# A change to a kernel

A Trainium2 kernel in raw Bass. Each change is traced through the code before it is run; then its result is given, and at the end why.

## The inputs

From the reference program:

~~~python
kernel_name = 'mk_gnn_preln_d1_gnn_r64_4a9130'
~~~

The reference program's inputs, by name, type and shape:

~~~text
x: float32 [50000, 256]
src: int32 [12500]
dst: int32 [12500]
edge_type_2: int32 [12500]
edge_weight: float32 [12500]
L0_gnn_W_src: float32 [256, 256]
L0_gnn_W_dst: float32 [256, 256]
L0_gnn_att_src: float32 [2, 8, 32]
L0_gnn_att_dst: float32 [2, 8, 32]
L0_gnn_bias: float32 [256]
L0_gnn_ln1_g: float32 [256]
L0_gnn_ln1_b: float32 [256]
L0_gnn_ln2_g: float32 [256]
L0_gnn_ln2_b: float32 [256]
L0_gnn_ffn_W1: float32 [1024, 256]
L0_gnn_ffn_b1: float32 [1024]
L0_gnn_ffn_W2: float32 [256, 1024]
L0_gnn_ffn_b2: float32 [256]
~~~

## The kernel

This version passes the check below. Parts that the changes do not touch are left out, as marked.

~~~python
from contextlib import ExitStack
import numpy as np
import concourse.bass as bass
from concourse import mybir
F32 = mybir.dt.float32
F32R = mybir.dt.float32r
I32 = mybir.dt.int32
ALU = mybir.AluOpType
ACT = mybir.ActivationFunctionType
AX = mybir.AxisListType.X
P = 128
TG = 4
GR = TG * P
HEADS = 8
BLOCKS = P // HEADS
EPS = 1e-5
BIG = 1e30
NODES = 50000
class Step:
    def __init__(self, k, off, turn=2):
        self.k, self.off, self.turn = k, off, turn
    def __add__(self, d):
        return Step(self.k, self.off + d, self.turn)
    def __sub__(self, d):
        return Step(self.k, self.off - d, self.turn)
    @property
    def n(self):
        return self.turn * self.k + self.off
    def before(self, bufs):
        return (self.turn // bufs) * self.k + self.off // bufs
    @property
    def half(self):
        return self.before(2)
    @property
    def par(self):
        return self.off % 2
    def exists(self, count):
        return not isinstance(self.n, int) or 0 <= self.n < count
def chunks(j):
    return [Step(j.k, 2 * j.off + q, 2 * j.turn) for q in range(2)]
def wait_count(eng, sem, count):
    if not (isinstance(count, int) and count <= 0):
        eng.wait_ge(sem, count)
AB = 4
LAG = 2
XB = 4
RB = 4
MB = 4
SB = 20
SBN = 6
RO = 4
ENDS_KEPT = 4
SPLITS = 9
NB = 4
TURN_AT = (1, 8)
PLACE_AT = range(4, 49, 3)
RSTD_AT = (len(PLACE_AT) + 8, len(PLACE_AT) + 18, len(PLACE_AT) + 58)
STATS2_AT = 12
RELU2_AT = 26
def steps(eng, body, first, last, lo, hi, turn=2):
    for s in range(first, lo):
        body(Step(0, s, turn))
    if hi > lo:
        with eng.Fori(lo // turn, hi // turn) as k:
            for s in range(turn):
                body(Step(k, s, turn))
    for s in range(max(lo, hi), last):
        body(Step(0, s, turn))
def build(nc, x, ends_cols, next_cols, type_cols, weight_cols, dst_line, w_src_t, w_dst_t,
          att_src, att_dst, bias, g1, b1, g2, b2, g1_cols, b1_cols, w1_t, ffn_b1_cols, w2_t, ffn_b2, out):
    NROWS, D = x.shape
    NT = NODES // P + 1
    NG = (NT + TG - 1) // TG
    NR = NT * P
    NCH = next_cols.shape[1]
    EP = NCH * P
    BW = EP // BLOCKS
    NPAIR = NCH // 2
    C = D // HEADS
    KC = D // P
    F = w1_t.shape[1]
    MF = F // P
    SC = 2 * HEADS
    WV = D + 2 * SC
    EMPTY = EP
    SQ = 32
    QS = P // SQ
    NQ = GR // SQ
    assert D == KC * P and NODES < NR <= NROWS and NCH % 2 == 0 and NCH < P and EP % BLOCKS == 0 and NPAIR > max(RELU2_AT, PLACE_AT[-1]) and NCH > RSTD_AT[2] and D == 2 * P and QS * KC * SQ == D
    sums = nc.dram_tensor("sums", (EP + P, D), F32, kind="Internal").ap()
    row_of = [nc.dram_tensor(f"row_of_{i}", (NROWS + P, 1), I32, kind="Internal").ap() for i in range(RB)]
    msgs = nc.dram_tensor("msgs", (EP, D), F32, kind="Internal").ap()
    line = nc.dram_tensor("line", (EP + 2, 1), I32, kind="Internal").ap()
    s_src = nc.dram_tensor("s_src", (EP, 1), I32, kind="Internal").ap()
    s_type = nc.dram_tensor("s_type", (EP, 1), I32, kind="Internal").ap()
    s_weight = nc.dram_tensor("s_weight", (EP, 1), I32, kind="Internal").ap()
    h_rows = [nc.dram_tensor(f"h_rows_{i}", (GR, D), F32, kind="Internal").ap() for i in range(2)]
    z_rows = [nc.dram_tensor(f"z_rows_{i}", (GR, D), F32, kind="Internal").ap() for i in range(2)]
# ... lines 99 to 101 left out
    with ExitStack() as ctx:
        def sb(name, shape, dt=F32):
            return ctx.enter_context(nc.sbuf_tensor(name, shape, dt))
        def sem(name):
            return ctx.enter_context(nc.semaphore(name))
# ... lines 107 to 114 left out
        minus_half = sb("minus_half", [P, 2 * TG])
        node_rows = sb("node_rows", [P, NT], I32)
        xt = [sb(f"xt_{n}", [P, KC, GR], F32R) for n in ("hi", "lo")]
        zt = [sb(f"zt_{n}", [P, 2, KC, GR], F32R) for n in ("hi", "lo")]
# ... lines 119 to 131 left out
        ARENA = 23552
        arena = sb("arena", [P, ARENA])
# ... lines 134 to 165 left out
        starts_here, whole, fin_keep, gin_keep = (part([NCH]) for _ in range(4))
# ... lines 167 to 183 left out
        prob = part([2 * HEADS, P])
        rec_out = arena[:, records_at:records_at + 2 * RO * D].rearrange("p (a b) -> p a b", a=2 * RO)
        assert 2 * RO * D <= 2 * HEADS * P
        fix_ends = prob[:, 0:4, :].rearrange("p (a h) e -> p a (h e)", a=2)
        fix_rec = prob[:, 4:6, :].rearrange("p h e -> p (h e)")
        other_rows = prob[:, 6:2 * HEADS, :].rearrange("p h e -> p (h e)")[:, 0:(RB - 1) * NT].bitcast(I32).rearrange("p (b t) -> p b t", b=RB - 1)
        edge_p, own_p = prob[:, 0:HEADS, :], prob[:, HEADS:2 * HEADS, :]
        distance, eq = part([4, P]), part([4, P])
# ... lines 192 to 221 left out
        def pb(name):
            return ctx.enter_context(nc.psum_tensor(name, [P, 2, 512], F32))
        ps_t, ps_x, ps_f, ps_a = pb("ps_t"), pb("ps_x"), pb("ps_f"), pb("ps_a")
        (weights_in, rows_in, cols_in, consts, setup_step, hidden_in, hidden_pe, hidden_made, proj_hi_ready, weights_split, line_in,
# ... lines 226 to 228 left out
         scan_step, ends_ready, ends_turned, carry_ready, carry_turned, diff_ready, exp_ready, sums_ready, sums_carried, coef_ready, coef_turned, coef_out,
         vals_ready, line_turned, distance_made, eq_ready, agg_done, rec_made, fix_in, fix_step, fix_pe, fix_made, fix_stored, target_ready, target_step, node_rows_set,
         sp_gate, pool_gate, dve_gate, node_rows_in,
         n_stats, n_prepared, n_pow, n_scaled, nh_ready, nt_turned, nt_hi, nt_lo, lifted,
         y_made, y_stats, y_prepared, y_pow, y_scaled, z_ready, zt_turned, zt_hi, zt_lo,
# ... lines 234 to 240 left out
         scan_step ends_ready ends_turned carry_ready carry_turned diff_ready exp_ready sums_ready sums_carried coef_ready coef_turned coef_out
         vals_ready line_turned distance_made eq_ready agg_done rec_made fix_in fix_step fix_pe fix_made fix_stored target_ready target_step node_rows_set
         sp_gate pool_gate dve_gate node_rows_in
         n_stats n_prepared n_pow n_scaled nh_ready nt_turned nt_hi nt_lo lifted
         y_made y_stats y_prepared y_pow y_scaled z_ready zt_turned zt_hi zt_lo
# ... lines 246 to 248 left out
        def sem_pair(name):
            return [sem(f"{name}_{i}") for i in range(2)]
        rec_in, stored = (sem_pair(n) for n in ("rec_in", "stored"))
        msg_stored = [sem(f"msg_stored_{i}") for i in range(MB)]
        agg_stored = [sem(f"agg_stored_{i}") for i in range(RO)]
        x_in = [sem(f"x_in_{i}") for i in range(NB)]
        rows_stored = [sem(f"rows_stored_{i}") for i in range(RB)]
        gathered = [sem(f"gathered_{i}") for i in range(XB)]
        msg_loaded = [sem(f"msg_loaded_{i}") for i in range(SB // 2)]
        def wide(a, dims):
            return a.to_broadcast(dims)
        def records_stored(eng):
            for i in range(RO):
                eng.wait_ge(agg_stored[i], 16 * ((NPAIR + RO - 1 - i) // RO))
        def loaded(j):
            b = j.off % SB
            return msg_soon[:, 2 * b:2 * b + 2, :] if b < SBN else msg_late[:, 2 * (b - SBN):2 * (b - SBN) + 2, :]
        def load_ends(eng, c):
            to = 2 * (NPAIR - ENDS_KEPT)
            eng.dma_start(fix_ends[c:to:2, :, :], sums[0:EP].rearrange("(j p c) d -> c j p d", p=P, c=2)[c][0:NPAIR - ENDS_KEPT, 0:P:P - 1, :]).then_inc(fix_in, 16)
        def by_quarter(a):
            return a.rearrange("p (q b f) -> p q b f", q=QS, b=KC)
        def by_half(a):
            return a.rearrange("p (b q f) -> p q b f", q=QS, b=KC)
        def acc(i):
            return ps_a if i.par == 0 else ps_t
        def tiles(g):
            return min(TG, NT - TG * g.n)
        def node_buf(g):
            return (g.off + NPAIR) % NB
        def front_stats(eng, f):
            wait_count(eng, x_stats, TG * f.n)
            for t in range(TG):
                eng.bn_stats(stat[:, t, :], xb[:, f.off % XB, t, :]).then_inc(stat_step, 1)
            eng.wait_ge(stat_step, TG * f.n + TG)
            eng.sem_inc(dve_gate, 1)
            for t in range(TG):
                eng.bn_aggr(mv[:, f.off % 4, t, :], stat[:, t, :]).then_inc(x_stats, 1)
        def front_slots(q):
            return min(2, NPAIR - 2 * q), slice(2 * (q % 2), 2 * (q % 2) + min(2, NPAIR - 2 * q))
        def front_root(eng, q):
            pairs, at = front_slots(q)
            eng.wait_ge(x_stats, TG * (2 * q + pairs))
            eng.activation(root[:, at, :], mv[:, at, :, 1], ACT.Sqrt, bias=eps[:, :], scale=1.0).then_inc(x_root, 1)
# ... lines 293 to 309 left out
        def front_relu(eng, f):
            eng.wait_ge(x_scaled, f.n // 2 + 1)
            wait_count(eng, xt_turned, KC * (f.n - 1))
            for t in range(TG):
                eng.activation(h[:, f.par, t, :], xb[:, f.off % XB, t, :], ACT.Relu,
                               bias=shift[:, f.off % 4, t:t + 1], scale=rstd[:, f.off % 4, t:t + 1]).then_inc(h_ready, 1)
        def front_turn(eng, f):
            eng.wait_ge(h_ready, TG * f.n + TG)
            wait_count(eng, xt_lo, KC * f.n)
            for k in range(KC):
                for t in range(TG):
                    ins = eng.transpose(ps_t[:, k, t * P:(t + 1) * P], h[:, f.par, t, k * P:(k + 1) * P],
                                        ident[:, :])
                ins.then_inc(xt_turned, 1)
        def front_hi(eng, f):
            wait_count(eng, xs_done, TG * (f.n - 1))
            for k in range(KC):
                eng.wait_ge(xt_turned, KC * f.n + k + 1)
                eng.copy(zt[0][:, f.par, k, :], ps_t[:, k, :]).then_inc(xt_hi, 1)
        def front_lo(eng, f):
            wait_count(eng, xs_done, TG * (f.n - 1))
            for k in range(KC):
                eng.wait_ge(xt_hi, KC * f.n + k + 1)
                eng.tensor_tensor(zt[1][:, f.par, k, :], ps_t[:, k, :], zt[0][:, f.par, k, :].bitcast(F32),
                                  ALU.subtract).then_inc(xt_lo, 1)
# ... lines 335 to 351 left out
        PAIR_LOOP = (NPAIR, NPAIR, XB)
        SUM_LOOP = (NPAIR, NPAIR, SB)
        NODE_LOOP = (NG, NG, 4)
        block = ctx.enter_context(nc.Block())
        @block.sync
        def _(sp):
            sp.dma_start(edge_ends.rearrange("p c o -> p (c o)"), ends_cols).then_inc(cols_in, 16)
            sp.dma_start(next_i, next_cols).then_inc(cols_in, 16)
            sp.dma_start(type_i, type_cols).then_inc(cols_in, 16)
            sp.dma_start(ew, weight_cols).then_inc(cols_in, 16)
            sp.dma_start(line_row, dst_line).then_inc(line_in, 16)
            def quarter(q):
                return slice(SQ * q, SQ * q + SQ)
            def rows_of(a, q):
                return a.rearrange("(q b f) n -> q f b n", q=QS, b=KC)[q]
            def cols_of(a, q):
                return a.rearrange("o (q b f) -> q f (b o)", q=QS, b=KC)[q]
            for q in range(QS):
                sp.dma_start(w1[quarter(q)], rows_of(w1_t, q)).then_inc(hidden_in, 16)
                sp.dma_start(b1_col[quarter(q)], cols_of(b1, q), allow_slow_non_contiguous=True).then_inc(hidden_in, 16)
            sp.dma_start(hidden_bias[:, :], ffn_b1_cols).then_inc(hidden_in, 16)
            sp.dma_start(w2, w2_t.rearrange("(m p) n -> p m n", p=P)).then_inc(rows_in, 16)
            for q in range(QS):
                sp.dma_start(w_lift[quarter(q)], rows_of(w_src_t, q)).then_inc(rows_in, 16)
                sp.dma_start(g1_col[quarter(q)], cols_of(g1, q), allow_slow_non_contiguous=True).then_inc(rows_in, 16)
            for n, a in enumerate((bias, g1, b1, g2, b2, ffn_b2)):
                sp.dma_start(rows[:, n, :], a.to_broadcast([P, D])).then_inc(rows_in, 16)
            sp.wait_ge(line_in, 16)
            sp.wait_ge(in_order, 1)
            sp.dma_start(line_ch[0:NCH, :], bass.AP(line.tensor, 0, [[P, NCH], [1, P + 2]])).then_inc(line_ch_in, 16)
            sp.wait_ge(empty_set, 1)
            sp.wait_ge(rows_in, 16 * (7 + 2 * QS))
            sp.dma_start(sums[EMPTY:EMPTY + P, :], rows[:, 0, :]).then_inc(empty_stored, 16)
            for i in range(RB):
                sp.dma_start(row_of[i][0:NR, :].rearrange("(p t) o -> p (t o)", p=P), node_rows[:, :]).then_inc(rows_cleared, 16)
            def load_nodes(g):
                b = node_buf(g)
                if g.n < NB:
                    sp.wait_ge(h_ready, TG * (NPAIR - NB + g.n + 1))
                wait_count(sp, nh_ready, TG * (g.n - NB + 1))
                sp.sem_inc(sp_gate, 1)
                wait_count(sp, x_res_ready, g.n - NB + 1)
                sp.dma_start(xb[:, b, 0:tiles(g), :], x_tiles[:, bass.ds(TG * g.n, tiles(g)), :]).then_inc(x_in[b], 16)
            def pair(j):
                if not j.exists(NPAIR):
                    return
                sp.wait_ge(msg_made, 2 * j.n + 2)
                sp.dma_start(msgs.rearrange("(j p c) d -> j p c d", p=P, c=2)[j.n],
                             msg_out[:, j.off % MB, :, :]).then_inc(msg_stored[j.off % MB], 16)
                g = j.n - (NPAIR - NB - 2)
                if 0 <= g < NB:
                    load_nodes(Step(0, g, 4))
            steps(sp, pair, 0, NPAIR, *PAIR_LOOP)
            def load_pair(j):
                if not j.exists(NPAIR):
                    return
                b = j.off % SB
                if j.n < SBN:
                    sp.wait_ge(msg_stored[j.n % MB], 16 * (j.n // MB + 1))
                if j.n == SBN:
                    sp.wait_ge(alpha_ready, 1)
                    for i in range(MB):
                        sp.wait_ge(msg_stored[i], 16 * ((NPAIR + MB - 1 - i) // MB))
                wait_count(sp, agg_done, j.n + 1 - SB)
                sp.dma_start(loaded(j), msgs.rearrange("(j p c) d -> j p c d", p=P, c=2)[j.n]).then_inc(msg_loaded[b // 2], 16)
            def sum_pair(j):
                load_pair(j + SB - 1)
                if not j.exists(NPAIR):
                    return
                b = 2 * (j.off % RO)
                if j.n == NPAIR - 1:
                    for k in range(NPAIR - ENDS_KEPT - RO, NPAIR - ENDS_KEPT):
                        sp.wait_ge(agg_stored[k % RO], 16 * (k // RO + 1))
                    for c in range(2):
                        load_ends(sp, c)
                sp.wait_ge(rec_made, j.n + 1)
                if j.n >= NPAIR - ENDS_KEPT:
                    for c in range(2):
                        sp.dma_start(fix_ends[2 * j.n + c:2 * j.n + c + 1, :, :], rec_out[0:P:P - 1, b + c, :]).then_inc(fix_in, 16)
                sp.dma_start(sums[0:EP].rearrange("(j p c) d -> j p c d", p=P, c=2)[j.n],
                             rec_out[:, b:b + 2, :]).then_inc(agg_stored[j.off % RO], 16)
            steps(sp, sum_pair, 1 - SB, NPAIR, *SUM_LOOP)
            def quarters(n, tile, rows_n, stored_n, landed, turned, to):
                wait_count(sp, landed, 64 * (n - 1))
                sp.dma_start(rows_n[n % 2].rearrange("(t p) d -> p t d", p=P), tile).then_inc(stored_n, 16)
                sp.wait_ge(stored_n, 16 * (n + 1))
                wait_count(sp, turned, n)
                for q in range(QS):
                    sp.dma_start(to[SQ * q:SQ * q + SQ, :, :], rows_n[n % 2].rearrange("(j n) (q e) -> q n j e", n=SQ, q=QS)[q]).then_inc(landed, 16)
            def nodes(i):
                g, o, n, b = i + 4, i - 1, i + 1, i + 3
                if g.exists(NG) and g.n >= NB:
                    load_nodes(g)
                if n.exists(NG) and n.n >= 1:
                    sp.wait_ge(z_ready, n.n + 1)
                    quarters(n.n - 1, z, z_rows, z_stored, z_quarters, z_turned, zq)
                if b.exists(NG):
                    sp.wait_ge(nh_ready, TG * b.n + TG)
                    quarters(b.n - 2, h[:, b.par, :, :], h_rows, h_stored, h_quarters, h_turned, hq)
                if o.exists(NG):
                    sp.wait_ge(out_ready, o.n + 1)
                    sp.dma_start(out_tiles[:, bass.ds(TG * o.n, tiles(o)), :], ob[:, o.par, 0:tiles(o), :]).then_inc(stored[o.par], 16)
            steps(sp, nodes, -1, NG + 1, *NODE_LOOP)
            sp.wait_ge(stored[0], 16 * ((NG + 1) // 2))
            if NG > 1:
                sp.wait_ge(stored[1], 16 * (NG // 2))
        @block.gpsimd
        def _(pool):
            pool.memset(ident[:, :], 0.0).then_inc(consts, 1)
            pool.memset(ones[:, :], 1.0).then_inc(consts, 1)
            pool.memset(eps[:, :], EPS).then_inc(consts, 1)
            pool.memset(minus_half[:, :], -0.5).then_inc(consts, 1)
            pool.memset(node_rows[:, :], EMPTY).then_inc(empty_set, 1)
            pool.iota(target_i, pattern=[[P, NCH]], base=0, channel_multiplier=1).then_inc(consts, 1)
            pool.iota(place_i.rearrange("p (j c) -> p j c", c=2), pattern=[[2 * P, NPAIR], [1, 2]], base=0, channel_multiplier=2).then_inc(consts, 1)
            pool.iota(chunk_i[:, 0:1], pattern=[[1, 1]], base=0, channel_multiplier=1).then_inc(consts, 1)
            pool.iota(chunk_i[:, 1:2], pattern=[[1, 1]], base=EP + 1, channel_multiplier=1).then_inc(consts, 1)
            pool.memset(bounds, 1.0).then_inc(consts, 1)
            pool.iota(flag_i, pattern=[[1, 1]], base=NROWS, channel_multiplier=1).then_inc(consts, 1)
            pool.wait_ge(consts, 10)
            pool.affine_select(out=ident[:, :], in_=ident[:, :], compare_op=ALU.not_equal, fill=1.0, base=0,
                               pattern=[[-1, P]], channel_multiplier=1).then_inc(consts, 1)
            pool.affine_select(out=upper, in_=bounds[:, 0, :], compare_op=ALU.is_gt, fill=0.0, base=0,
                               pattern=[[1, NCH]], channel_multiplier=-1).then_inc(consts, 1)
            pool.affine_select(out=lower, in_=bounds[:, 1, :], compare_op=ALU.is_gt, fill=0.0, base=0,
                               pattern=[[-1, NCH]], channel_multiplier=1).then_inc(consts, 1)
            pool.wait_ge(flag_done, 1)
            pool.wait_ge(line_in, 16)
            pool.wait_ge(cols_in, 16 * 4)
            disorder = pool.value_load(flag_i[0:1, 0:1], min_val=0, max_val=EP)
            with pool.If(disorder > 0):
                pool.wait_ge(weights_split, 2 * KC)
                pool.dma_start(all_dst, line_row[0:1, 1:EP + 1].to_broadcast([P, EP])).then_inc(all_in, 16)
                pool.iota(all_num, pattern=[[1, BW]], base=0, channel_multiplier=0).then_inc(num_ready, 1)
                pool.wait_ge(ranked, 2)
                pool.wait_ge(all_in, 16)
                pool.wait_ge(num_ready, 1)
                with pool.Fori(0, NCH) as c:
                    for n, a in enumerate((rank_i, rank1_i, src_i, dst_i, type_i, ew.bitcast(I32))):
                        pool.tensor_copy(moved[:, n:n + 1], a[:, bass.ds(c, 1)]).then_inc(moved_copied, 1)
                    pool.wait_ge(moved_copied, 6 * c + 6)
                    pool.sem_inc(pool_gate, 1)
                    for to, at, n in ((s_src, 0, 2), (line, 1, 3), (s_type, 0, 4), (s_weight, 0, 5)):
                        pool.indirect_dma_start(to, bass.IndirectOffsetOnAxis(ap=moved[:, at:at + 1], axis=0),
                                                moved[:, n:n + 1], None).then_inc(sorted_out, 16)
                    pool.wait_ge(sorted_out, 64 * c + 64)
                    pool.sem_inc(pool_gate, 1)
                for to, of in ((src_i, s_src), (dst_i, line[1:EP + 1]), (next_i, line[2:EP + 2]), (type_i, s_type),
                               (ew.bitcast(I32), s_weight)):
                    pool.dma_start(to, of.rearrange("(c p) o -> p (c o)", p=P), allow_slow_non_contiguous=True).then_inc(sorted_in, 16)
                pool.wait_ge(sorted_in, 16 * 5)
            pool.memset(flag_f, 0.0).then_inc(in_order, 1)
            def gather(j):
                if not j.exists(NPAIR):
                    return
                b = j.off % XB
                for t in range(TG):
                    wait_count(pool, h_ready, TG * (j.n - XB) + t + 1)
                    at = edge_ends[:, 2 * j.n + t % 2, 1 - t // 2:2 - t // 2]
                    pool.indirect_dma_start(xb[:, b, t, :], None, x,
                                            bass.IndirectOffsetOnAxis(ap=at, axis=0)).then_inc(gathered[b], 16)
            def place(c):
                if c.n in RSTD_AT:
                    input_rstd(Step(0, RSTD_AT.index(c.n), 4))
                b = c.off % RB
                wait_count(pool, rows_stored[b], 16 * c.before(RB))
                pool.sem_inc(pool_gate, 1)
                pool.indirect_dma_start(row_of[b], bass.IndirectOffsetOnAxis(ap=records[:, c.n, 0:1], axis=0),
                                        records[:, c.n, 1:2], None).then_inc(rows_stored[b], 16)
            def input_rstd(g):
                pool.wait_ge(n_prepared, 2 * g.n + 2)
                wait_count(pool, nh_ready, TG * (g.n - 1))
                pool.tensor_tensor(n_rstd[:, g.par, :], n_var[:, g.par, :], minus_half[:, 0:TG], ALU.pow).then_inc(n_pow, 1)
                pool.wait_ge(n_pow, g.n + 1)
                pool.tensor_tensor(n_shift[:, g.par, :], n_mm[:, g.par, :], n_rstd[:, g.par, :], ALU.mult).then_inc(n_scaled, 1)
            def pair(j):
                gather(j)
                if j.n == PLACE_AT[0]:
                    pool.wait_ge(target_ready, 1)
                    pool.wait_ge(rows_cleared, 16 * RB)
                if j.n in PLACE_AT:
                    place(Step(0, PLACE_AT.index(j.n), NCH))
            pool.wait_ge(in_order, 1)
            steps(pool, pair, 0, NPAIR, *PAIR_LOOP)
            steps(pool, place, len(PLACE_AT), NCH, NCH, NCH, RB)
            for i in range(RB):
                pool.wait_ge(rows_stored[i], 16 * ((NCH + RB - 1 - i) // RB))
            pool.wait_ge(rec_made, 1)
            for to, of in zip([node_rows[:, :]] + [other_rows[:, i, :] for i in range(RB - 1)], row_of):
                pool.dma_start(to, of[0:NR, :].rearrange("(p t) o -> p (t o)", p=P)).then_inc(node_rows_in, 16)
            def gather_records(g):
                wait_count(pool, rec_in[g.par], 64 * g.half)
                wait_count(pool, y_made, 2 * (g.n - 1))
                pool.sem_inc(pool_gate, 1)
                for t in range(tiles(g)):
                    at = node_rows[:, TG * g.n + t:TG * g.n + t + 1]
                    pool.indirect_dma_start(rec[:, g.par, t, :], None, sums,
                                            bass.IndirectOffsetOnAxis(ap=at, axis=0)).then_inc(rec_in[g.par], 16)
            def first_rstd(n):
                pool.wait_ge(y_prepared, 2 * n.n + 2)
                wait_count(pool, z_ready, n.n)
                pool.tensor_tensor(y_rstd, y_var, minus_half[:, 0:TG], ALU.pow).then_inc(y_pow, 1)
                pool.wait_ge(y_pow, n.n + 1)
                pool.tensor_tensor(y_shift, y_mm, y_rstd, ALU.mult).then_inc(y_scaled, 1)
            def second_rstd(o):
                pool.wait_ge(u_prepared, o.n + 1)
                pool.tensor_tensor(u_rstd, u_var, minus_half[:, 0:TG], ALU.pow).then_inc(u_scaled, 1)
            def input_residual(n):
                b = node_buf(n)
                pool.wait_ge(x_in[b], 16 * (n.before(NB) + 1))
                wait_count(pool, out_ready, n.n - NB + 1)
                pool.tensor_tensor(x_res[:, n.off % NB], xb[:, b, :, :], wide(rows[:, 4:5, :], [P, TG, D]), ALU.add).then_inc(x_res_ready, 1)
            def first_residual(n):
                pool.wait_ge(z_ready, n.n + 1)
                wait_count(pool, u_ready, 2 * (n.n - 1))
                if n.n == 0:
                    for t in range(TG):
                        ins = pool.tensor_tensor(by_quarter(res[:, n.par, t, :]), by_half(z[:, t, :]), by_quarter(rows[:, 1, :]), ALU.mult)
                    ins.then_inc(res_part, 1)
                else:
                    pool.tensor_tensor(res[:, n.par], z, wide(rows[:, 1:2, :], [P, TG, D]), ALU.mult).then_inc(res_part, 1)
                pool.wait_ge(res_part, n.n + 1)
                pool.tensor_tensor(res[:, n.par], res[:, n.par], wide(rows[:, 2:3, :], [P, TG, D]), ALU.add).then_inc(res_ready, 1)
            def input_lo(a):
                pool.wait_ge(nt_hi, KC * a.n + KC)
                pool.tensor_tensor(xt[1][:, :, :], h_t, xt[0][:, :, :].bitcast(F32), ALU.subtract).then_inc(nt_lo, KC)
            def z_rest(n):
                pool.wait_ge(zt_hi, KC * n.n + KC)
                pool.tensor_tensor(zt[1][:, n.par, :, :], z_t, zt[0][:, n.par, :, :].bitcast(F32), ALU.subtract).then_inc(zt_lo, KC)
# ... lines 581 to 609 left out
            input_residual(Step(0, 1, 4))
            pool.wait_ge(node_rows_set, RB - 1)
            pool.wait_ge(fix_stored, 16)
            for g in range(2):
# ... lines 614 to 616 left out
        def _(act):
# ... lines 618 to 628 left out
            def ffn_hi():
                act.wait_ge(setup_step, 16 + KC + 1 + D // SQ)
                for k in range(KC):
                    act.copy(lift[0][:, k, :], w_lift[:, k, :]).then_inc(proj_hi_ready, 1)
                for k in range(KC):
                    act.copy(ffn1[0][:, k, :], w1[:, k, :]).then_inc(proj_hi_ready, 1)
                act.copy(ffn2[0][:, :, :], w2).then_inc(proj_hi_ready, 1)
# ... lines 636 to 653 left out
            def input_relu(a):
                act.wait_ge(n_scaled, a.n + 1)
                wait_count(act, nt_turned, KC * min(a.n - 1, 2))
                wait_count(act, h_stored, 16 * (a.n - 3))
                for t in range(TG):
                    to, of = h[:, a.par, t, :], xb[:, node_buf(a), t, :]
                    act.activation(by_half(to) if a.n < 2 else to, by_quarter(of) if a.n < 2 else of, ACT.Relu,
                                   bias=n_shift[:, a.par, t:t + 1], scale=n_rstd[:, a.par, t:t + 1]).then_inc(nh_ready, 1)
# ... lines 662 to 668 left out
            def equals(j):
                act.wait_ge(line_turned, j.n + 1)
                wait_count(act, agg_done, j.n - 1)
                two = slice(2 * j.par, 2 * j.par + 2)
                for q in range(2):
                    act.activation(distance[:, 2 * j.par + q, :], ps_f[:, j.par, q * P:(q + 1) * P], ACT.Abs,
                                   bias=minus_dst[:, 2 * j.n + q:2 * j.n + q + 1], scale=1.0).then_inc(distance_made, 1)
                act.wait_ge(distance_made, 2 * j.n + 2)
                act.activation(eq[:, two, :], distance[:, two, :], ACT.Relu, bias=ones[:, :], scale=-1.0).then_inc(eq_ready, 1)
            def gelu(i, m):
                n = MF * i.n + m
                act.wait_ge(f_done, n + 1)
                wait_count(act, act_used, n + 1 - AB)
                act.activation(act_hi[:, m % AB, :], ps_f[:, m % 2, :], ACT.Gelu, bias=hidden_bias[:, m:m + 1]).then_inc(act_hi_ready, 1)
                act.activation(ps_f[:, m % 2, :], ps_f[:, m % 2, :], ACT.Gelu, bias=hidden_bias[:, m:m + 1]).then_inc(act_f_ready, 1)
            def input_hi(a):
                wait_count(act, lifted, TG * a.n)
                if a.n >= 2:
                    act.wait_ge(h_turned, a.n - 1)
                    act.copy(xt[0][:, :, :], h_t).then_inc(nt_hi, KC)
                    return
                for k in range(KC):
                    act.wait_ge(nt_turned, KC * a.n + k + 1)
                    act.copy(xt[0][:, k, :], ps_t[:, k, :]).then_inc(nt_hi, 1)
            def first_norm(n):
                act.wait_ge(y_scaled, n.n + 1)
                wait_count(act, zt_turned, KC * min(n.n, 1))
                wait_count(act, z_stored, 16 * (n.n - 1))
                wait_count(act, res_part, n.n)
                for t in range(TG):
                    to, of = z[:, t, :], y[:, t, :]
                    ins = act.activation(by_half(to) if n.n == 0 else to, by_quarter(of) if n.n == 0 else of, ACT.Identity, bias=y_shift[:, t:t + 1],
                                         scale=y_rstd[:, t:t + 1])
                ins.then_inc(z_ready, 1)
            def z_hi(n):
                wait_count(act, f_done, MF * (n.n - 1))
                if n.n >= 1:
                    act.wait_ge(z_turned, n.n)
                    act.copy(zt[0][:, n.par, :, :], z_t).then_inc(zt_hi, KC)
                    return
                for k in range(KC):
                    act.wait_ge(zt_turned, KC * n.n + k + 1)
                    act.copy(zt[0][:, n.par, k, :], ps_t[:, k, :]).then_inc(zt_hi, 1)
            def nodes(i):
                n, a, b = i + 1, i + 2, i + 3
                on, norm, front = i.exists(NG), n.exists(NG), a.exists(NG)
                if not on and norm:
                    first_norm(n)
                    z_hi(n)
                if not on:
                    return
                for m in range(MF):
                    if m == 2 and norm:
                        first_norm(n)
                    if m == 4 and front:
                        input_hi(a)
                    if m == 6 and b.exists(NG):
                        input_relu(b)
                    if m == 6 and norm:
                        z_hi(n)
                    gelu(i, m)
            def sum_pair(j):
                equals(j)
                if j.n - 1 in TURN_AT:
                    input_hi(Step(0, TURN_AT.index(j.n - 1), 4))
                if j.n == RELU2_AT:
                    input_relu(Step(0, 2, 4))
            act.wait_ge(masks_made, 1)
            steps(act, sum_pair, 0, NPAIR, *SUM_LOOP)
            steps(act, nodes, -1, NG, *NODE_LOOP)
        @block.vector
        def _(dve):
            def link(ins, s, n):
                ins.then_inc(s, 1)
                dve.wait_ge(s, n)
            dve.wait_ge(cols_in, 16 * 4)
            dve.wait_ge(consts, 13)
            link(dve.tensor_copy(trash, flag_i), flag_sum, 1)
            link(dve.tensor_tensor(target_f, dst_i, next_i, ALU.is_gt), flag_sum, 2)
            dve.tensor_reduce(flag_f, target_f, AX, ALU.add).then_inc(flag_sum, 1)
            dve.wait_ge(flag_pe, 1)
            dve.tensor_copy(flag_i[0:1, :], ps_a[0:1, 0, 0:1]).then_inc(flag_done, 1)
            dve.wait_ge(weights_in, 16 * 6)
            n = 0
            for k in range(KC):
                for v in range(4):
                    w = w_src if v < 2 else w_dst
                    link(dve.tensor_tensor(att_prod, w[:, k, :], att[:, v, :], ALU.mult), setup_step, n + 1)
                    link(dve.tensor_reduce(proj_f[:, k, v * HEADS:(v + 1) * HEADS], att_prod.rearrange("p (h c) -> p h c", h=HEADS),
                                           AX, ALU.add), setup_step, n + 2)
                    n += 2
            for c0, c1, of in ((0, D, w_src), (D, WV, proj_f)):
                for k in range(KC):
                    dve.wait_ge(proj_hi_ready, k + 1 if c0 == 0 else KC + k + 1)
                    dve.tensor_tensor(proj[1][:, k, c0:c1], of[:, k, :], proj[0][:, k, c0:c1].bitcast(F32), ALU.subtract).then_inc(weights_split, 1)
            def ffn_scale():
                dve.wait_ge(rows_in, 16 * (7 + 2 * QS))
                for k in range(KC):
                    dve.tensor_scalar(w1[:, k, :], w1[:, k, :], g1_col[:, k:k + 1], None, ALU.mult).then_inc(setup_step, 1)
                dve.tensor_tensor(rows[:, 2, :], rows[:, 2, :], rows[:, 5, :], ALU.add).then_inc(setup_step, 1)
                for q in range(QS):
                    for k in range(KC):
                        p, c = slice(SQ * q, SQ * q + SQ), SQ * (KC * q + k)
                        dve.tensor_tensor(w_lift[p, k, c:c + SQ], w_lift[p, k, c:c + SQ], ident[p, p], ALU.add).then_inc(setup_step, 1)
            def ffn_lo():
                dve.wait_ge(proj_hi_ready, 4 * KC + 1)
                for k in range(KC):
                    dve.tensor_tensor(lift[1][:, k, :], w_lift[:, k, :], lift[0][:, k, :].bitcast(F32), ALU.subtract).then_inc(weights_split, 1)
                for k in range(KC):
                    dve.tensor_tensor(ffn1[1][:, k, :], w1[:, k, :], ffn1[0][:, k, :].bitcast(F32), ALU.subtract).then_inc(weights_split, 1)
                dve.tensor_tensor(ffn2[1][:, :, :], w2, ffn2[0][:, :, :].bitcast(F32), ALU.subtract).then_inc(weights_split, 1)
            link(dve.tensor_copy(dst_f[:, 1:NCH + 1], dst_i), flag_sum, 4)
            disorder = dve.value_load(flag_i[0:1, 0:1], min_val=0, max_val=EP)
            with dve.If(disorder > 0):
                dve.tensor_copy(number_f, target_i).then_inc(rank_step, 1)
                dve.wait_ge(all_in, 16)
                dve.wait_ge(num_ready, 1)
                with dve.Fori(0, NCH) as c:
                    ops = 3 * BLOCKS + 1
                    mine, num = dst_f[:, bass.ds(c + 1, 1)], number_f[:, bass.ds(c, 1)]
                    for q in range(BLOCKS):
                        at = slice(q * BW, (q + 1) * BW)
                        dve.wait_ge(rank_step, ops * c + 3 * q + 1)
                        dve.tensor_scalar(cmp_a, all_dst[:, at], mine, None, ALU.is_lt, ALU.add,
                                          accum_out=counts[:, 2 * q:2 * q + 1]).then_inc(rank_step, 1)
                        dve.tensor_scalar(cmp_b, all_num, float(q * BW), num, ALU.add, ALU.is_lt).then_inc(rank_step, 1)
                        dve.wait_ge(rank_step, ops * c + 3 * q + 3)
                        dve.scalar_tensor_tensor(out=cmp_a, in0=all_dst[:, at], scalar=mine, in1=cmp_b, op0=ALU.is_equal,
                                                 op1=ALU.mult, accum_out=counts[:, 2 * q + 1:2 * q + 2]).then_inc(rank_step, 1)
                    dve.wait_ge(rank_step, ops * c + 3 * BLOCKS + 1)
                    dve.tensor_reduce(rank_f[:, bass.ds(c, 1)], counts, AX, ALU.add).then_inc(rank_step, 1)
                dve.wait_ge(rank_step, (3 * BLOCKS + 1) * NCH + 1)
                dve.tensor_copy(rank_i, rank_f).then_inc(ranked, 1)
                dve.tensor_scalar(rank1_i, rank_f, 1.0, None, ALU.add).then_inc(ranked, 1)
            dve.wait_ge(in_order, 1)
            dve.tensor_copy(dst_f[:, 1:NCH + 1], dst_i).then_inc(target_step, 1)
            dve.tensor_copy(type_1, type_i).then_inc(target_step, 1)
            dve.tensor_tensor(last, dst_i, next_i, ALU.not_equal).then_inc(target_step, 1)
            dve.wait_ge(target_step, 3)
            dve.tensor_scalar(type_0, type_1, -1.0, 1.0, ALU.mult, ALU.add).then_inc(cols_ready, 1)
            link(dve.tensor_scalar(minus_dst, dst_f[:, 1:NCH + 1], -1.0, None, ALU.mult), target_step, 4)
            link(dve.tensor_scalar(target_f, dst_f[:, 1:NCH + 1], trash, None, ALU.subtract), target_step, 5)
            link(dve.tensor_tensor(target_f, target_f, last, ALU.mult), target_step, 6)
            dve.tensor_scalar(target_i, target_f, trash, None, ALU.add).then_inc(target_ready, 1)
            def message(j):
                src = ps_f if j.par == 0 else ps_a
                wait_count(dve, msg_stored[j.off % MB], 16 * j.before(MB))
                dve.wait_ge(xs_out, 2 * j.n + 2)
                for q in range(2):
                    dve.scalar_tensor_tensor(out=msg_out[:, j.off % MB, q, :], in0=src[:, q, 0:D], scalar=ew[:, 2 * j.n + q:2 * j.n + q + 1],
                                             in1=base[:, 2 * j.par + q, :], op0=ALU.mult, op1=ALU.subtract).then_inc(msg_made, 1)
# ... lines 820 to 868 left out
            def step(ins):
                count[0] += 1
                ins.then_inc(mask_step, 1)
            def settle():
                dve.wait_ge(mask_step, count[0])
            C = slice(0, NCH)
# ... lines 875 to 949 left out
            def tick(ins):
                ticks[0] += 1
                ins.then_inc(scan_step, 1)
                dve.wait_ge(scan_step, ticks[0])
            C = slice(0, NCH)
            def scan(to, mask, of, first, op0, op1, turn=1):
                for hd in range(HEADS):
                    dve.tensor_tensor_scan(to[C, hd, ::turn], mask[C, ::turn], of[C, hd, ::turn], first, op0, op1).then_inc(scan_step, 1)
                ticks[0] += HEADS
                dve.wait_ge(scan_step, ticks[0])
# ... lines 960 to 1004 left out
            def weigh(j):
                b = j.off % SB
                dve.wait_ge(msg_loaded[b // 2], 32 * j.before(SB) + (32 if (j - j.n % 2 + 1).exists(NPAIR) else 16))
                m = loaded(j).rearrange("p c (h d) -> p c h d", h=HEADS)
                dve.tensor_tensor(m, m, alpha[:, 2 * j.n:2 * j.n + 2, :].rearrange("p c (h o) -> p c h o", o=1).to_broadcast([P, 2, HEADS, D // HEADS]),
                                  ALU.mult).then_inc(vals_ready, 1)
            def record(j):
                dve.wait_ge(agg_done, j.n + 1)
                wait_count(dve, agg_stored[j.off % RO], 16 * j.before(RO))
                dve.tensor_tensor(rec_out[:, 2 * (j.off % RO):2 * (j.off % RO) + 2, :], ps_a[:, j.par, :].rearrange("p (c d) -> p c d", c=2),
                                  wide(rows[:, 0:1, :], [P, 2, D]), ALU.add).then_inc(rec_made, 1)
            def sum_pair(j):
                if j.exists(NPAIR):
                    weigh(j)
                if (j - 1).exists(NPAIR):
                    record(j - 1)
                if j.n - 2 in TURN_AT:
                    input_lo(Step(0, TURN_AT.index(j.n - 2), 4))
                if j.n == STATS2_AT:
                    input_stats(Step(0, 2, 4))
            def lift_add(n):
                wait_count(dve, z_ready, n.n)
                dve.wait_ge(rec_in[n.par], 64 * n.half + 16 * tiles(n))
                dve.sem_inc(dve_gate, 1)
                for k in range(2):
                    dve.wait_ge(lifted, TG * n.n + 2 * k + 2)
                    dve.tensor_tensor(y[:, 2 * k:2 * k + 2, :], ps_x[:, k, :].rearrange("p (t d) -> p t d", t=2),
                                      rec[:, n.par, 2 * k:2 * k + 2, :], ALU.add).then_inc(y_made, 1)
# ... lines 1033 to 1044 left out
            def turn(n, landed, of, to, turned):
                dve.wait_ge(landed, 64 * (n + 1))
                dve.transpose(to.rearrange("p k n -> p (k n)"), of.rearrange("p j (k f) -> p k j f", k=KC)).then_inc(turned, 1)
            def turn_input(a):
                wait_count(dve, nt_lo, KC * a.n)
                turn(a.n - 2, h_quarters, hq, h_t, h_turned)
            def turn_z(n):
                wait_count(dve, zt_lo, KC * n.n)
                turn(n.n - 1, z_quarters, zq, z_t, z_turned)
            def input_lo(a):
                for k in range(KC):
                    dve.wait_ge(nt_hi, KC * a.n + k + 1)
                    dve.tensor_tensor(xt[1][:, k, :], ps_t[:, k, :], xt[0][:, k, :].bitcast(F32), ALU.subtract).then_inc(nt_lo, 1)
            def z_rest(n):
                for k in range(KC):
                    dve.wait_ge(zt_hi, KC * n.n + k + 1)
                    dve.tensor_tensor(zt[1][:, n.par, k, :], ps_t[:, k, :], zt[0][:, n.par, k, :].bitcast(F32),
                                      ALU.subtract).then_inc(zt_lo, 1)
            def add_ffn(o):
                dve.wait_ge(act_used, MF * o.n + MF)
                dve.wait_ge(res_ready, o.n + 1)
                wait_count(dve, out_ready, o.n)
                for k in range(2):
                    dve.tensor_tensor(u[:, 2 * k:2 * k + 2, :], acc(o)[:, k, :].rearrange("p (t d) -> p t d", t=2),
                                      res[:, o.par, 2 * k:2 * k + 2, :], ALU.add).then_inc(u_ready, 1)
# ... lines 1070 to 1075 left out
                for t in range(TG):
                    dve.bn_aggr(u_mv[:, t, :], u_stat[:, t, :]).then_inc(u_stats, 1)
                dve.wait_ge(u_stats, 2 * TG * o.n + 2 * TG)
                wait_count(dve, u_scaled, o.n)
                dve.tensor_scalar(u_var, u_mv[:, :, 1], EPS, None, ALU.add).then_inc(u_prepared, 1)
            def centre(o):
                for t in range(TG):
                    dve.scalar_tensor_tensor(out=u[:, t, :], in0=u[:, t, :], scalar=u_mv[:, t, 0:1], in1=rows[:, 3, :],
                                             op0=ALU.subtract, op1=ALU.mult).then_inc(out_step, 1)
            def finish(o):
                dve.wait_ge(u_scaled, o.n + 1)
                wait_count(dve, stored[o.par], 16 * o.half)
                dve.wait_ge(out_step, TG * o.n + TG)
                dve.wait_ge(x_res_ready, o.n + 1)
                for t in range(TG):
                    ins = dve.scalar_tensor_tensor(out=ob[:, o.par, t, :], in0=u[:, t, :], scalar=u_rstd[:, t:t + 1],
                                                   in1=x_res[:, o.off % NB, t, :], op0=ALU.mult, op1=ALU.add)
                ins.then_inc(out_ready, 1)
            def act_rest(i, m):
                n = MF * i.n + m
                dve.wait_ge(act_f_ready, n + 1)
                wait_count(dve, act_used, n + 1 - AB)
                dve.tensor_tensor(act_lo[:, m % AB, :], ps_f[:, m % 2, :], act_hi[:, m % AB, :].bitcast(F32),
                                  ALU.subtract).then_inc(act_lo_ready, 1)
            def nodes(i):
                o, n, a, g = i - 1, i + 1, i + 2, i + 3
                back, on, norm, front = o.exists(NG), i.exists(NG), n.exists(NG), a.exists(NG)
                if norm and not on:
                    lift_add(n)
                if norm:
                    first_stats(n)
                if norm and not on:
                    z_rest(n)
                    lift_add(a)
                if on:
                    act_rest(i, 0)
                if on and g.exists(NG):
                    input_stats(g)
                if on:
                    act_rest(i, 1)
                if back:
                    add_ffn(o)
                if on:
                    act_rest(i, 2)
                if on and front:
                    turn_input(a)
                if on:
                    act_rest(i, 3)
                if back:
                    second_stats(o)
                if on:
                    act_rest(i, 4)
                if back:
                    centre(o)
                if on:
                    act_rest(i, 5)
                if on and norm:
                    turn_z(n)
                if back:
                    finish(o)
                if on:
                    act_rest(i, 6)
                if on and front:
                    lift_add(a)
                if on:
                    act_rest(i, 7)
            steps(dve, sum_pair, 0, NPAIR + 1, *SUM_LOOP)
            dve.wait_ge(node_rows_in, 16 * RB)
            for i in range(RB - 1):
                link(dve.tensor_tensor(node_rows[:, :], node_rows[:, :], other_rows[:, i, :], ALU.min), node_rows_set, i + 1)
            dve.wait_ge(fix_in, 16 * (2 + 2 * ENDS_KEPT))
            dve.tensor_tensor(fix_ends[C, 1, :], fix_ends[C, 1, :], rows[C, 0, :], ALU.subtract).then_inc(fix_step, 1)
            dve.wait_ge(fix_pe, 1)
            dve.tensor_tensor(fix_rec[C], ps_a[C, 0, 0:D], fix_ends[C, 0, :], ALU.add).then_inc(fix_made, 1)
            steps(dve, nodes, -1, NG + 1, *NODE_LOOP)
        @block.tensor
        def _(pe):
            pe.wait_ge(consts, 13)
            pe.wait_ge(flag_sum, 3)
            pe.matmul(ps_a[0:1, 0, 0:1], flag_f, ones[:, :], start=True, stop=True).then_inc(flag_pe, 1)
            pe.wait_ge(hidden_in, 16 * (1 + 2 * QS))
            for m in range(MF):
                for k in range(KC):
                    ins = pe.matmul(ps_a[:, 1, m:m + 1], w1[:, k, m * P:(m + 1) * P], b1_col[:, k:k + 1],
                                    start=(k == 0), stop=(k == KC - 1))
            ins.then_inc(hidden_pe, 1)
            def pair(j):
                if j.n == 1:
                    pe.wait_ge(hidden_made, 1)
                if (j + 1).exists(NPAIR):
                    front_turn(pe, j + 1)
                if j.exists(NPAIR):
                    for t in range(TG):
                        front_project(pe, j, t, WV if t < 2 else D + SC)
            pe.wait_ge(bounds_step, 1)
            for n, at in enumerate((1, P, 0)):
                ins = pe.transpose(ps_x[:, 0, n * NCH:(n + 1) * NCH], line_f[0:NCH, at:at + 1].to_broadcast([NCH, P]), ident[0:NCH, 0:NCH])
            ins.then_inc(bounds_turned, 1)
            pe.wait_ge(weights_split, 2 * KC)
            pe.wait_ge(bounds_step, 2)
            steps(pe, pair, -1, NPAIR, *PAIR_LOOP)
            pe.wait_ge(alpha_ready, 1)
            pe.wait_ge(xt_lo, KC * NPAIR)
            for of, to in ((alpha, ps_t), (own, ps_x)):
                for hd in range(HEADS):
                    ins = pe.transpose(to[0:NCH, hd // 4, (hd % 4) * P:(hd % 4 + 1) * P], of[:, :, hd], ident[:, :])
                ins.then_inc(alpha_turned, 1)
            pe.wait_ge(msg_made, 2 * NPAIR)
            pe.wait_ge(ends_ready, 1)
            pe.transpose(ps_f[0:HEADS, 0, 0:NCH], scan_b[0:NCH, :, 0], ident[0:NCH, 0:NCH])
            pe.transpose(ps_f[0:HEADS, 0, P:P + NCH], scan_b[0:NCH, :, P - 1], ident[0:NCH, 0:NCH]).then_inc(ends_turned, 1)
            pe.wait_ge(carry_ready, 2)
            pe.transpose(ps_f[0:NCH, 1, 0:HEADS], fin[0:HEADS, :], ident[0:HEADS, 0:HEADS])
            pe.transpose(ps_f[0:NCH, 1, HEADS:2 * HEADS], gin[0:HEADS, :], ident[0:HEADS, 0:HEADS]).then_inc(carry_turned, 1)
            pe.wait_ge(sums_ready, 1)
            pe.matmul(ps_f[0:NCH, 0, 0:HEADS], up[0:NCH, :], scan_b[0:NCH, :, P - 1], start=True, stop=True, skip_group_check=True)
            pe.matmul(ps_f[0:NCH, 0, HEADS:2 * HEADS], down[0:NCH, :], scan_b[0:NCH, :, 0], start=True, stop=True, skip_group_check=True).then_inc(sums_carried, 1)
            pe.wait_ge(coef_ready, 1)
            for k in range(2):
                for q in range(4):
                    ins = pe.transpose(ps_t[:, k, q * P:q * P + NCH], edge_p[0:NCH, 4 * k + q, :], ident[0:NCH, 0:NCH])
                ins.then_inc(coef_turned, 1)
            def line(j):
                wait_count(pe, distance_made, 2 * (j.n - 1))
                for q in range(2):
                    at = 2 * j.n + q + 1
                    ins = pe.transpose(ps_f[:, j.par, q * P:(q + 1) * P], dst_f[:, at:at + 1].to_broadcast([P, P]), ident[:, :])
                ins.then_inc(line_turned, 1)
            def sum_pair(j):
                if (j + 1).exists(NPAIR):
                    line(j + 1)
                if j.exists(NPAIR):
                    pe.wait_ge(eq_ready, j.n + 1)
                    pe.wait_ge(vals_ready, j.n + 1)
                    wait_count(pe, rec_made, j.n - 1)
                    for q in range(2):
                        ins = pe.matmul(ps_a[:, j.par, q * D:(q + 1) * D], eq[:, 2 * j.par + q, :], loaded(j)[:, q, :],
                                        start=True, stop=True, skip_group_check=True)
                    ins.then_inc(agg_done, 1)
                if j.n in TURN_AT:
                    turn_input(Step(0, TURN_AT.index(j.n), 4))
                if j.n == TURN_AT[0] + 3:
# ... lines 1218 to 1244 left out
            def turn_input(a):
                pe.wait_ge(nh_ready, TG * a.n + TG)
                wait_count(pe, zt_lo, KC * (a.n - 1))
                for k in range(KC):
                    for t in range(TG):
                        ins = pe.transpose(ps_t[:, k, t * P:(t + 1) * P], h[:, a.par, t, k * P:(k + 1) * P], ident[:, :])
                    ins.then_inc(nt_turned, 1)
# ... lines 1252 to 1266 left out
            def turn_z(n, front):
                pe.wait_ge(z_ready, n.n + 1)
                pe.wait_ge(nt_lo, KC * (n + front).n + KC)
                for k in range(KC):
                    for t in range(TG):
                        ins = pe.transpose(ps_t[:, k, t * P:(t + 1) * P], z[:, t, k * P:(k + 1) * P], ident[:, :])
                    ins.then_inc(zt_turned, 1)
# ... lines 1274 to 1293 left out
            pe.wait_ge(fix_step, 1)
            pe.wait_ge(rec_made, NPAIR)
            pe.matmul(ps_a[0:NCH, 0, 0:D], up[0:NCH, :], fix_ends[0:NCH, 1, :], start=True, stop=True).then_inc(fix_pe, 1)
            steps(pe, nodes, -1, NG + 1, *NODE_LOOP)
def kernel(x, src, dst, edge_type_2, edge_weight, L0_gnn_W_src, L0_gnn_W_dst, L0_gnn_att_src, L0_gnn_att_dst,
# ... lines 1299 to 1309 left out
    def padded(v, fill):
        return np.concatenate([v, np.full(ep - e, fill, v.dtype)])
    def columns(v, parts=P):
        return np.ascontiguousarray(v.reshape(-1, parts).T)
# ... lines 1314 to 1339 left out
    args = {k: nc.dram_tensor(f"in_{k}", v.shape, mybir.dt.from_np(v.dtype), kind="ExternalInput").ap()
            for k, v in put.items()}
    out = nc.dram_tensor("out_0", (rows, d), F32, kind="ExternalOutput").ap()
# ... lines 1343 to 1346 left out
~~~

## The check

Each version is built for the chip and then run in the instruction-level simulator with its race detector on. The run must end, and the outputs must be finite and agree with the reference within bounds. A version can fail by a data race, a semaphore race, a deadlock, NaN or inf, wrong values, a read of memory that it has not written, or a refusal by the build. The simulator fills memory that was never written with NaN and refuses most reads of bytes that still belong to an earlier tile.

## Change 1, to the kernel above

~~~diff
--- before.py
+++ after.py
@@ -419,18 +419,14 @@
                 if not j.exists(NPAIR):
                     return
                 b = 2 * (j.off % RO)
-                if j.n == NPAIR - 1:
-                    for k in range(NPAIR - ENDS_KEPT - RO, NPAIR - ENDS_KEPT):
-                        sp.wait_ge(agg_stored[k % RO], 16 * (k // RO + 1))
-                    for c in range(2):
-                        load_ends(sp, c)
                 sp.wait_ge(rec_made, j.n + 1)
-                if j.n >= NPAIR - ENDS_KEPT:
-                    for c in range(2):
-                        sp.dma_start(fix_ends[2 * j.n + c:2 * j.n + c + 1, :, :], rec_out[0:P:P - 1, b + c, :]).then_inc(fix_in, 16)
                 sp.dma_start(sums[0:EP].rearrange("(j p c) d -> j p c d", p=P, c=2)[j.n],
                              rec_out[:, b:b + 2, :]).then_inc(agg_stored[j.off % RO], 16)
             steps(sp, sum_pair, 1 - SB, NPAIR, *SUM_LOOP)
+            for k in range(NPAIR - ENDS_KEPT - RO, NPAIR - ENDS_KEPT):
+                sp.wait_ge(agg_stored[k % RO], 16 * (k // RO + 1))
+            for c in range(2):
+                load_ends(sp, c)
             def quarters(n, tile, rows_n, stored_n, landed, turned, to):
                 wait_count(sp, landed, 64 * (n - 1))
                 sp.dma_start(rows_n[n % 2].rearrange("(t p) d -> p t d", p=P), tile).then_inc(stored_n, 16)
@@ -451,6 +447,7 @@
                 if o.exists(NG):
                     sp.wait_ge(out_ready, o.n + 1)
                     sp.dma_start(out_tiles[:, bass.ds(TG * o.n, tiles(o)), :], ob[:, o.par, 0:tiles(o), :]).then_inc(stored[o.par], 16)
+            sp.wait_ge(fix_in, 16 * (2 + 2 * ENDS_KEPT))
             steps(sp, nodes, -1, NG + 1, *NODE_LOOP)
             sp.wait_ge(stored[0], 16 * ((NG + 1) // 2))
             if NG > 1:
@@ -735,6 +732,10 @@
                     input_relu(Step(0, 2, 4))
             act.wait_ge(masks_made, 1)
             steps(act, sum_pair, 0, NPAIR, *SUM_LOOP)
+            for n in range(NPAIR - ENDS_KEPT, NPAIR):
+                act.wait_ge(rec_made, n + 1)
+                for c in range(2):
+                    act.dma_start(fix_ends[2 * n + c:2 * n + c + 1, :, :], rec_out[0:P:P - 1, 2 * (n % RO) + c, :]).then_inc(fix_in, 16)
             steps(act, nodes, -1, NG, *NODE_LOOP)
         @block.vector
         def _(dve):
@@ -1140,13 +1141,13 @@
                 if on:
                     act_rest(i, 7)
             steps(dve, sum_pair, 0, NPAIR + 1, *SUM_LOOP)
-            dve.wait_ge(node_rows_in, 16 * RB)
-            for i in range(RB - 1):
-                link(dve.tensor_tensor(node_rows[:, :], node_rows[:, :], other_rows[:, i, :], ALU.min), node_rows_set, i + 1)
             dve.wait_ge(fix_in, 16 * (2 + 2 * ENDS_KEPT))
             dve.tensor_tensor(fix_ends[C, 1, :], fix_ends[C, 1, :], rows[C, 0, :], ALU.subtract).then_inc(fix_step, 1)
             dve.wait_ge(fix_pe, 1)
             dve.tensor_tensor(fix_rec[C], ps_a[C, 0, 0:D], fix_ends[C, 0, :], ALU.add).then_inc(fix_made, 1)
+            dve.wait_ge(node_rows_in, 16 * RB)
+            for i in range(RB - 1):
+                link(dve.tensor_tensor(node_rows[:, :], node_rows[:, :], other_rows[:, i, :], ALU.min), node_rows_set, i + 1)
             steps(dve, nodes, -1, NG + 1, *NODE_LOOP)
         @block.tensor
         def _(pe):
~~~

### Trace

1. The diff, hunk by hunk.
 - SP `sum_pair`: the `j.n == NPAIR - 1` block (four `agg_stored` waits, two `load_ends`) and the four trips of `fix_ends` copies from `rec_out` leave the loop.
 - SP after the loop: the same `agg_stored` waits and two `load_ends` (DRAM `sums` to `fix_ends`, `fix_in` +32).
 - SP before `nodes`: new wait `fix_in` at 16 * (2 + 2 * 4) = 160.
 - ACT after its sum loop: for the last four pairs, a `rec_made` wait and two DMAs `rec_out` to `fix_ends`, `fix_in` +16 each.
 - DVE: the fix sequence (`fix_in`, `fix_step`, `fix_pe`, `fix_made`) moves ahead of the `node_rows` minimum (`node_rows_in`, `node_rows_set`).

2. `fix_in` total. SP adds 2 * 16 = 32 and ACT adds 4 * 2 * 16 = 128, together 160. Both waits ask for 160. Two DGE queues share the semaphore, and the Trainium skill (DMA page) warns that partial increments of DMAs sharing one semaphore say nothing about an individual DMA. Here only the full sum is awaited, which requires every engine increment of all ten. The sharing is harmless.

3. Which `rec_out` slots does ACT read? DVE's `record` writes `2 * (j.off % RO)`, two rows. SUM_LOOP has lo = hi = NPAIR, so `steps` unrolls everything with k = 0 and j.off = j.n. ACT reads `2 * (n % RO) + c`, the same rows. For n = NPAIR-4 the wait is `rec_made` at NPAIR-3, raised by the completed DVE write of that record; for n = NPAIR-1 it is NPAIR. Bytes are written first in each case.

4. Can a later record overwrite a slot while ACT's DMA reads it? `record(j)` waits only for `agg_stored`, which no longer stands near the ACT read. The last records are NPAIR-4 to NPAIR-1, four consecutive numbers modulo RO = 4, hence four different slots. A record NPAIR would be needed to reuse NPAIR-4's slot, and `(j - 1).exists(NPAIR)` excludes it. The question closes for the loop.

5. Node phase reuse of arena bytes. DVE enters `nodes` only after `dve.wait_ge(fix_in, 160)`. SP now has the same wait. ACT's first node body calls `first_norm(0)`, which waits for `y_scaled` 1; that comes from Pool's `first_rstd`, fed by `y_prepared`, fed by DVE after its `fix_in` wait. Pool's gathers follow `fix_stored`; the lines between 581 and 609 that store the fix are left out. `fix_made` comes after DVE's `fix_in` wait, but how Pool consumes it is not printed.

6. `load_ends` ordering. It reads `sums` for pairs 0 to NPAIR-5. The waits cover k = NPAIR-8 to NPAIR-5, one per slot. Older pairs on a slot were completed before `record` reused it (`agg_stored` at 16 * before). All `sums` rows read have therefore landed. Rows of the last four pairs are not read: `[0:NPAIR - ENDS_KEPT, ...]`.

7. Is there now a semaphore race on `agg_stored`? By the time of the wait for k = NPAIR-5, store NPAIR-1 on the same slot has also been issued. Could its increments meet the wait of 16 * (k//4 + 1)? Store NPAIR-1 needs `rec_made` NPAIR, and `record(NPAIR-1)` first waited for `agg_stored` at 16 * ((NPAIR-1)//4), which equals that very threshold. So the value was reached by store NPAIR-5 before store NPAIR-1 could be issued. The same causal chain applies to k = NPAIR-8, -7 and -6 with stores NPAIR-4, -3 and -2. No ambiguous increment remains.

8. Overlaps inside `prob`. `fix_ends` is rows 0:4, `fix_rec` rows 4:6, `other_rows` rows 6:16. NT = 50000 // 128 + 1 = 391, and 3 * 391 = 1173 words fit in 10 * 128 = 1280. The fix sequence may now run while Pool's `node_rows_in` loads are landing, but they touch disjoint words. `node_rows` itself takes no part in the fix. The minimum still waits for 16 * RB = 64.

9. `fix_ends` writers against each other. `load_ends` covers partitions c, c+2, ... below 2 * (NPAIR-4); ACT covers 2n+c from 2 * (NPAIR-4) to 2 * NPAIR - 1 = NCH - 1. They are disjoint and together fill the NCH rows which `fix_ends[C, ...]` reads. Source `rec_out[0:P:P - 1, ...]` gives two partitions by D, destination one partition by two by D, the shape SP used.

10. Earlier readers of `edge_p`, the same bytes as `fix_ends`. PE's transposes of `edge_p` precede all its aggregate matmuls in order, and the skill's tensor engine page says MATMULs complete in program order. `rec_made` follows `agg_done`, so ACT's wait covers them. For SP, the last loop trip waited for `rec_made` NPAIR.

11. Deadlock check. ACT reaches its DMAs after `sum_pair` NPAIR-1, whose `eq_ready` feeds PE, then `agg_done`, then DVE `record(NPAIR-1)` at trip NPAIR. DVE then waits for `fix_in`: ACT's eight copies need only `rec_made`, SP's two need `rec_made` and `agg_stored`. SP's new wait needs the same ten, none of which comes from SP's node phase. PE waits for `fix_step` and `rec_made` NPAIR, then raises `fix_pe`; DVE raises `fix_made`. Nothing printed in that path needs `node_rows_set`. Pool waits for `node_rows_set` 3 after issuing the four loads, and DVE supplies it later. The visible graph has no cycle.

12. PSUM and engine legality. The fix matmul writes `ps_a` bank 0 after `rec_made` NPAIR, so no `record` is reading it; DVE reads it only after `fix_pe`. ACT is an HWDGE issuer, and the DMA is plain F32 SBUF to SBUF with no cast, legal per the skill's DMA page. All names used in the ACT code are in the enclosing scope, and no new storage is allocated.

13. The left-out parts of `nodes`, `part` and Pool's fix store cannot be checked. The riskiest new access is ACT's read of `rec_out` with no store semaphore of its own. It is closed by four distinct final slots and by the `fix_in` wait of 160 before DVE and SP enter the node phase. The forecast is that the version passes.

Verdict before the run: it passes the check (chance of passing: 90 in 100).

### Result

The version passed the check.

## Why change 1 passed

A near version failed with a data race:

~~~text
RaceCondition: Single-core race (core 0)
WRITE(arena) without proper synchronization with prior op READ(arena) that updates fix_in to 144, but this WRITE only waited on fix_in >= 0. Both are SDMA packets (numbered per (queue, engine) ring, over the whole run, in the order their producers registered them): prior is packets on HWDGE queue of Activation (qActDynamicHW) engines 0,1 (#12 on engine 0); current is packets on HWDGE queue of SP (qSPDynamicHW) engines 0,1,2,3,4,5,6,7,8,9,10,11,12,13,14,15 (#189 on engine 0): different DMA queues, and nothing but a waited semaphore orders packets across queues. Remedy: wait the earlier DMA's se [cut]
[cut]
~~~

From that version to this one:

~~~diff
--- before.py
+++ after.py
@@ -448,4 +448,5 @@
                     sp.wait_ge(out_ready, o.n + 1)
                     sp.dma_start(out_tiles[:, bass.ds(TG * o.n, tiles(o)), :], ob[:, o.par, 0:tiles(o), :]).then_inc(stored[o.par], 16)
+            sp.wait_ge(fix_in, 16 * (2 + 2 * ENDS_KEPT))
             steps(sp, nodes, -1, NG + 1, *NODE_LOOP)
             sp.wait_ge(stored[0], 16 * ((NG + 1) // 2))
~~~

The weak place is SP's entry into `nodes`. The eight `rec_out` copies now sit on ACT's queue, while SP goes on with its own DMAs. At i = -1 the first SP load is `quarters(0, ...)` into `hq`. Its printed `nh_ready` wait of 12 can be met by `input_relu` in ACT's sum loop at `RELU2_AT`, before the ACT copies. Its `h_stored` wait covers its own DRAM store but not the ACT copies, and the `landed` and `turned` waits are skipped at n = 0.

The near version lacks only `sp.wait_ge(fix_in, 16 * (2 + 2 * ENDS_KEPT))`. Its message names an ACT-queue READ of `arena` raising `fix_in` to 144 and an SP-queue WRITE that waited on `fix_in >= 0`. The pair is likely a `rec_out` copy and the `hq` load; the placement of `hq` is not printed.

The added wait asks for 16 * 10 = 160, the sum of eight ACT and two SP copies, so all have finished. The deciding rule is the message's: only a waited semaphore orders packets across queues. The skill's DMA page likewise gives the completion semaphore as the ordering.

Before the change the `rec_out` copies were on SP's own queue, and the simulator accepted that. With no wait on a completion semaphore between two DMAs, the skill page promises read completion only within one SDMA engine's queue and nothing across engines.

The trace in hindsight. The forecast was right. Step 5 with the count of 160 in step 2 decided it: SP and DVE both wait for all ten copies before the node phase. Step 5 did not follow SP's first node load, whose `nh_ready` wait of 12 does not cover the ACT copies; the near run shows that the SP wait is essential.

Step 4 is false in "`record(j)` waits only for `agg_stored`": it also has `dve.wait_ge(agg_done, j.n + 1)`. Its conclusion about four distinct slots stands. Step 10 is loose in calling `edge_p` the same bytes as `fix_ends`: `edge_p` is rows 0:8 of `prob` and `fix_ends` only rows 0:4, but its ordering argument stands.

Steps 5 and 13 named the left-out Pool lines and arena layout. The pass settles for the simulator that they hold neither a race nor a deadlock; a chip run is not run.

To carry over. When DMAs that read a shared arena move to another engine's queue, find the old queue's next write into the bytes they read and check that it is ordered after the full completion count of the moved reads, by its issuing engine's own wait or through another engine's wait.
